# A change to a kernel

A Trainium2 kernel in raw Bass. Each change is traced through the code before it is run; then its result is given, and at the end why.

## The inputs

The reference program's inputs, by name, type and shape:

~~~text
x: float32 [32, 64, 256]
ctx_2048: float32 [32, 64, 256]
mask_BxS2_bf1: bool [32, 64]
L0_xattn_ln1_w: float32 [256]
L0_xattn_ln1_b: float32 [256]
L0_xattn_q_w: float32 [256, 256]
L0_xattn_q_b: float32 [256]
L0_xattn_k_w: float32 [256, 256]
L0_xattn_k_b: float32 [256]
L0_xattn_v_w: float32 [256, 256]
L0_xattn_v_b: float32 [256]
L0_xattn_cproj_w: float32 [256, 256]
L0_xattn_cproj_b: float32 [256]
L0_xattn_ln2_w: float32 [256]
L0_xattn_ln2_b: float32 [256]
L0_xattn_fc_w: float32 [256, 1024]
L0_xattn_fc_b: float32 [1024]
L0_xattn_proj_w: float32 [1024, 256]
L0_xattn_proj_b: float32 [256]
~~~

## The kernel

This version passes the check below. Parts that the changes do not touch are left out, as marked.

~~~python
from contextlib import ExitStack
import numpy as np
import concourse.bass as bass
from concourse import mybir
F32 = mybir.dt.float32
F32R = mybir.dt.float32r
BF16 = mybir.dt.bfloat16
U8 = mybir.dt.uint8
ALU = mybir.AluOpType
ACT = mybir.ActivationFunctionType
AX = mybir.AxisListType
P = 128
B, S, D, H = 32, 64, 256, 16
HD = D // H
INNER = 4 * D
N = B * S
KC = D // P
MB = INNER // P
GT = 256
TT = GT // P
G = N // GT
# ... lines 22 to 24 left out
SCALE = 1.0 / float(np.sqrt(np.float32(HD)))
MASKED = -(2.0 ** 100)
PARTS = 3
Q_SLOTS = (0, 0, 0, 1, 1, 2)
K_SLOTS = (0, 1, 2, 0, 1, 0)
MASK_ROW = HD * len(Q_SLOTS)
# ... lines 31 to 37 stand in the diff
    return (h % 8) * 2 + h // 8
class Group:
    def __init__(self, j, c):
        self.j, self.c = j, c
        self.slot = c % 2
    def count(self, per_group, k=0):
        const = per_group * self.c + k
        if isinstance(self.j, int):
            return 2 * per_group * self.j + const
        return self.j * (2 * per_group) + const
    def loads(self, per_load, before=0):
        const = per_load * (self.c // 2 + 1 - before)
        if isinstance(self.j, int):
            return per_load * self.j + const
        return self.j * per_load + const
    def start(self):
        return self.count(GT)
def wait(eng, sem, value):
    if isinstance(value, int) and value <= 0:
        return
    eng.wait_ge(sem, value)
def build(nc, x, ctx_t, mask, cols, cproj_b, proj_b, q_w, k_w, v_w, cproj_w, fc_w, proj_w, out):
# ... lines 60 to 62 left out
    out_rows = out.rearrange("(t p) d -> p t d", p=P)
    with ExitStack() as stack:
# ... lines 65 to 71 left out
        w_raw = {n: sb(f"w_raw_{n}", [P, KC, D]) for n in names}
        w_hi = {n: sb(f"w_hi_{n}", [P, KC, D], F32R) for n in names}
        w_lo = {n: sb(f"w_lo_{n}", [P, KC, D], F32R) for n in names}
        fc_raw = sb("fc_raw", [P, KC, INNER])
        fc_hi = sb("fc_hi", [P, KC, INNER], F32R)
        fc_lo = sb("fc_lo", [P, KC, INNER], F32R)
        proj_raw = sb("proj_raw", [P, MB, D])
        proj_hi = sb("proj_hi", [P, MB, D], F32R)
        proj_lo = sb("proj_lo", [P, MB, D], F32R)
        col = sb("col", [P, N_COLS])
        q_bias = sb("q_bias", [P, KC])
        fc_bias = sb("fc_bias", [P, MB])
# ... lines 84 to 97 left out
        ctx_in = [sb(f"ctx_in{s}", [P, KC, GT]) for s in range(2)]
        ctx_hi = sb("ctx_hi", [P, KC, GT], F32R)
        ctx_lo = sb("ctx_lo", [P, KC, GT], F32R)
# ... lines 101 to 109 left out
        q_stack = [sb(f"q_stack{s}", [P, H, GT], BF16) for s in range(2)]
        k_stack = [sb(f"k_stack{s}", [P, H, GT], BF16) for s in range(2)]
# ... lines 112 to 123 left out
        hb = [sb(f"hb{s}", [P, TT, D]) for s in range(2)]
# ... lines 125 to 132 left out
        g_hi = sb("g_hi", [P, MB, GT], F32R)
        g_lo = sb("g_lo", [P, MB, GT], F32R)
# ... lines 135 to 139 left out
        bank5 = psum("bank5", [P, 2, 256])
        bank6 = psum("bank6", [P, 2, 256])
        bank7 = psum("bank7", [P, 2, KC, P])
        n_t_ps = bank4[0:PARTS * H, 0, 0:P]
        fc_bank = [bank4, bank5, bank4, bank5]
        w_loaded = {n: sem(f"w_loaded_{n}") for n in ("q", "k", "v", "c", "fc", "proj")}
# ... lines 146 to 150 left out
        q_stacked = [sem(f"q_stacked{s}") for s in range(2)]
        k_stacked = [sem(f"k_stacked{s}") for s in range(2)]
        stored = [sem(f"stored{s}") for s in range(2)]
        idents_zeroed = sem("idents_zeroed")
        idents_ready = sem("idents_ready")
# ... lines 156 to 158 left out
        stacks_set = [sem(f"stacks_set{s}") for s in range(2)]
        v_zeroed = sem("v_zeroed")
        mask_ready = sem("mask_ready")
        vb_repeated = sem("vb_repeated")
        w_high = sem("w_high")
        w_split = sem("w_split")
        bias_summed = sem("bias_summed")
        bias_ready = sem("bias_ready")
# ... lines 167 to 177 left out
        mlp_made = sem("mlp_made")
# ... lines 179 to 182 left out
        v_even_kept = sem("v_even_kept")
# ... lines 184 to 188 left out
        gelued = sem("gelued")
# ... lines 190 to 205 left out
        v_odd_kept = sem("v_odd_kept")
# ... lines 207 to 211 left out
        g_split = sem("g_split")
        y_made = sem("y_made")
        ctx_high = sem("ctx_high")
        ctx_split = sem("ctx_split")
        rs1_made = sem("rs1_made")
        rs2_made = sem("rs2_made")
        xb_made = sem("xb_made")
        hb_made = sem("hb_made")
        k_third = sem("k_third")
# ... lines 221 to 231 stand in the diff
            for i in range(1, first):
                step(Group(0, i + 1), Group(0, i), Group(0, i - 1))
            if LOOPED:
                with eng.Fori(0, (last - first + 1) // 2) as j:
                    for c in range(2):
                        step(Group(j, c + first + 1), Group(j, c + first), Group(j, c + first - 1))
            else:
                for i in range(first, last + 1):
                    step(Group(0, i + 1), Group(0, i), Group(0, i - 1))
            for i in range(last + 1, G + 1):
                step(Group(0, i + 1) if i + 1 < G else None, Group(0, i) if i < G else None, Group(0, i - 1))
        @block.sync
        def _(sp):
            def stack_up(g, name, slots, stacks, stacked, made):
                for k in range(PARTS):
                    sp.wait_ge(made[k], g.count(1, 1))
                    for n in range(len(slots)):
                        if slots[n] == k:
                            sp.dma_start(stacks[g.slot][HD * n:HD * (n + 1), :, :]
                                         .rearrange("r (h m) t -> r h (m t)", m=KC),
                                         part[name, k][:].rearrange("p m t -> p (m t)")) \
                              .then_inc(stacked[g.slot], 16)
            def stack_mask(g):
                sp.dma_start(k_stack[g.slot][MASK_ROW:MASK_ROW + 1, :, :],
                             mask_row[0:1, bass.ds(g.start(), GT)].unsqueeze(1).broadcast_to([1, H, GT])) \
                  .then_inc(k_stacked[g.slot], 16)
            def stack_k(g):
                stack_up(g, "k", K_SLOTS, k_stack, k_stacked, (k_lead, k_second, k_third))
            def stack_q(g):
# ... lines 261 to 267 stand in the diff
            def step(a, b, c, ahead=True):
                if a is not None:
                    if c is None:
                        sp.wait_ge(stacks_set[1], 2)
                    wait(sp, shifted, a.count(4, -4))
                    stack_mask(a)
                    stack_k(a)
                    stack_q(a)
# ... lines 276 to 284 stand in the diff
                sp.dma_start(x_in[g.slot][:], x_rows[:, bass.ds(g.count(TT), TT), :]).then_inc(x_loaded[g.slot], 16)
            def load_ctx(g):
                wait(sp, ctx_split, g.count(1, -1))
                sp.dma_start(ctx_in[g.slot][:],
                             ctx_v[:, :, bass.ds(g.start(), GT)]).then_inc(ctx_loaded[g.slot], 16)
            def load_w(name, dst, w):
                sp.dma_start(dst[:], w.rearrange("(k p) n -> p k n", p=P)).then_inc(w_loaded[name], 16)
            load_ctx(Group(0, 0))
            load_w("k", w_raw["k"], k_w)
            load_x(Group(0, 0))
            load_w("v", w_raw["v"], v_w)
            sp.dma_start(col[:], cols[:, :]).then_inc(col_loaded, 16)
            load_w("q", w_raw["q"], q_w)
            sp.dma_start(mask_u8[:], mask.rearrange("(a n) -> a n", a=1)).then_inc(mask_loaded, 16)
            load_w("c", w_raw["c"], cproj_w)
            sp.dma_start(cb_rows[:], cproj_b.rearrange("(a n) -> a n", a=1).broadcast_to([P, D])).then_inc(rows_loaded, 16)
            load_w("fc", fc_raw, fc_w)
            sp.dma_start(pb_rows[:], proj_b.rearrange("(a n) -> a n", a=1).broadcast_to([P, D])).then_inc(rows_loaded, 16)
            load_ctx(Group(0, 1))
            load_x(Group(0, 1))
            load_w("proj", proj_raw, proj_w)
            first_step(Group(0, 0))
            step(Group(0, 1), Group(0, 0), None)
            if LOOPED:
                with sp.Fori(0, (G - 4) // 2) as j:
                    for c in range(2):
                        step(Group(j, c + 2), Group(j, c + 1), Group(j, c))
            else:
# ... lines 313 to 321 stand in the diff
            gp.memset(ident[:], 0.0).then_inc(idents_zeroed, 1)
            gp.memset(ident_b[:], 0.0).then_inc(idents_zeroed, 1)
            gp.memset(power[:], -0.5)
            pool.wait_ge(idents_zeroed, 2)
            for t in (ident, ident_b):
                gp.affine_select(out=t[:], in_=t[:], compare_op=ALU.not_equal, fill=1.0, base=0,
                                 pattern=[[-1, P]], channel_multiplier=1).then_inc(idents_ready, 1)
# ... lines 329 to 335 left out
            def rest_of_ctx(a):
                pool.wait_ge(ctx_loaded[a.slot], a.loads(16))
                wait(pool, v_made, a.count(1))
                pool.wait_ge(ctx_high, a.count(1, 1))
                gp.tensor_tensor(ctx_lo[:], ctx_in[a.slot][:], ctx_hi[:].bitcast(F32),
                                 ALU.subtract).then_inc(ctx_split, 1)
# ... lines 342 to 345 left out
            def x_and_bias(a):
                pool.wait_ge(x_loaded[a.slot], a.loads(16))
                wait(pool, hid_made, a.count(2, -2))
# ... lines 349 to 355 stand in the diff
                    gp.memset(v_bd[s][:], 0.0).then_inc(v_zeroed, 1)
                third(a, "k", k_second, k_stacked, 16 * LOADS_K, k_third)
                pool.wait_ge(bias_ready, 2)
                x_and_bias(a)
                third(a, "q", q_second, q_stacked, 16 * LOADS_Q, q_third)
                set_select()
            def step(a, b, c):
# ... lines 363 to 369 stand in the diff
                    third(a, "k", k_second, k_stacked, 16 * LOADS_K, k_third)
                    x_and_bias(a)
                if b is not None:
                    rest_of_o(b, 0)
                if a is not None:
                    third(a, "q", q_second, q_stacked, 16 * LOADS_Q, q_third)
                if b is not None:
# ... lines 377 to 382 stand in the diff
                if not (isinstance(g.j, int) and g.c == 0):
                    wait(pool, stacked[before.slot], before.loads(per_load))
                gp.tensor_tensor(part[n, 2][:], rest[n][:], part[n, 1][:], ALU.subtract).then_inc(made, 1)
            def row_scale(g, p):
                pool.wait_ge(var2_made, g.count(2, p + 1))
                gp.tensor_tensor(rs2[:, p:p + 1], ve2[:, p:p + 1], power[:, 0:1], ALU.pow).then_inc(rs2_made, 1)
            def keep_hidden(g, p):
                pool.wait_ge(hid_made, g.count(2, p + 1))
                if p == 0:
                    wait(pool, y_made, g.count(1, -1))
                gp.tensor_tensor(hb[g.slot][:, p, :], hid[:, p, :], pb_rows[:], ALU.add).then_inc(hb_made, 1)
            def rest_of_o(g, p):
                pool.wait_ge(o_high, g.count(2, p + 1))
                wait(pool, projected, g.count(2, p))
                gp.tensor_tensor(o_lo[:], o[:], o_hi[:].bitcast(F32), ALU.subtract).then_inc(o_split, 1)
            run_steps(pool, first_step, step)
        @block.scalar
        def _(act):
# ... lines 401 to 403 left out
            def lead(g, n, made, bank, bias, stacked, per_load, first):
                act.wait_ge(made, g.count(1, 1))
                before = Group(g.j, g.c - 1)
                if not (isinstance(g.j, int) and g.c == 0):
                    wait(act, stacked[before.slot], before.loads(per_load))
# ... lines 409 to 429 left out
            def chunk(g, m):
# ... lines 431 to 434 left out
                last.then_inc(gelued, 1)
            def high(dst, src, count):
                sc.copy(dst[:], src[:]).then_inc(count, 1)
            def high_of_ctx(a):
                act.wait_ge(ctx_loaded[a.slot], a.loads(16))
                wait(act, v_made, a.count(1))
                high(ctx_hi, ctx_in[a.slot], ctx_high)
            def keep_even_v(a, zeroed=False):
                act.wait_ge(v_made, a.count(1, 1))
                if zeroed:
                    act.wait_ge(v_zeroed, 2)
                wait(act, weighed, a.count(2, -2))
                for par in range(2):
                    last = sc.copy(
                        v_bd[a.slot][S * par:S * par + S, :, :, par, :]
                        .rearrange("p (t b) h d -> p t b h d", b=2)[:, :, 0, :, :],
                        bank6[0:S, :, :].rearrange("p t (h w d) -> p t h w d", w=2, d=HD)[:, :, :, par, :])
                last.then_inc(v_even_kept, 1)
            def high_of_z(a):
                act.wait_ge(z_turned, a.count(1, 1))
                wait(act, q_made, a.count(1))
                high(z_hi, bank1, z_high)
            def lead_k(a):
                lead(a, "k", k_made, bank0, col[:, COLS["k_b"]:COLS["k_b"] + KC], k_stacked, 16 * LOADS_K, k_lead)
            def lead_q(a):
                lead(a, "q", q_made, bank1, q_bias, q_stacked, 16 * LOADS_Q, q_lead)
            def first_step(a):
# ... lines 462 to 482 stand in the diff
                for k in range(KC):
                    w2 = col[:, COLS["ln2_w"] + k:COLS["ln2_w"] + k + 1]
                    sc.activation(fc_hi[:, k, :], fc_raw[:, k, :], ACT.Copy, scale=w2).then_inc(w_high, 1)
                act.wait_ge(idents_ready, 2)
            def step(a, b, c):
# ... lines 488 to 492 left out
                    lead_k(a)
                if b is not None:
                    keep_maxima(b, 0)
# ... lines 496 to 505 stand in the diff
                    act.wait_ge(z2_turned, c.count(1, 1))
                    wait(act, fc_made, c.count(4))
                    high(z2_hi, bank0, z2_high)
                if b is not None:
                    exp(b, 1)
# ... lines 511 to 516 stand in the diff
                    o_lead(b, 0)
                if c is not None:
                    if c.c == 0 and isinstance(c.j, int):
                        act.wait_ge(bias_ready, 3)
# ... lines 521 to 527 left out
                if b is not None and c is None:
                    act.wait_ge(w_loaded["proj"], 16)
# ... lines 530 to 532 left out
        def _(dve):
            ve = nc.vector
            def rest_of_w(name, count):
                dve.wait_ge(w_high, count)
                ve.tensor_tensor(w_lo[name][:], w_raw[name][:], w_hi[name][:].bitcast(F32),
                                 ALU.subtract).then_inc(w_split, 1)
            def carry_wait():
                ve.memset(wait_carrier[:], 0.0)
            def maxima(g, p):
                dve.wait_ge(scored, g.count(2, p + 1))
                ve.reduce_max(mx[:], scores[:, :, :].rearrange("p s (h k) -> p (s h) k", k=S),
                              AX.X).then_inc(maxed, 1)
                dve.wait_ge(maxed, g.count(2, p + 1))
                wait(dve, n_turned, g.count(2, p))
                ve.tensor_scalar(n_parts[:, 0, :], mx[:], -1.0, None, ALU.mult).then_inc(n_lead, 1)
                dve.wait_ge(n_lead, g.count(2, p + 1))
                ve.scalar_tensor_tensor(n_rest[:], mx[:], -1.0, n_parts[:, 0, :],
                                        ALU.mult, ALU.subtract).then_inc(n_left, 1)
                dve.wait_ge(n_left, g.count(2, p + 1))
                ve.tensor_copy(n_parts[:, 1, :], n_rest[:]).then_inc(n_second, 1)
                dve.wait_ge(n_second, g.count(2, p + 1))
                ve.tensor_tensor(n_parts[:, 2, :], n_rest[:], n_parts[:, 1, :], ALU.subtract).then_inc(n_split, 1)
            def hidden(g, p):
                bank = (bank1, bank5)[p]
                dve.wait_ge(projected, g.count(2, p + 1))
                dve.wait_ge(xb_made, g.count(1, 1))
                wait(dve, hb_made, g.count(2, p - 1))
                ve.tensor_tensor(hid[:, p, :], bank[:, 0, :], xb[g.slot][:, p, :], ALU.add).then_inc(hid_made, 1)
                dve.wait_ge(hid_made, g.count(2, p + 1))
                ve.bn_stats(st2[:, p, :], hid[:, p, :]).then_inc(st2_made, 1)
                dve.wait_ge(st2_made, g.count(2, p + 1))
                carry_wait()
                ve.bn_aggr(mv2[:, p, :], st2[:, p, :]).then_inc(mv2_made, 1)
                dve.wait_ge(mv2_made, g.count(2, p + 1))
                ve.tensor_scalar(ve2[:, p:p + 1], mv2[:, p, 1:2], EPS, None, ALU.add).then_inc(var2_made, 1)
            def normal2(g, p):
                dve.wait_ge(rs2_made, g.count(2, p + 1))
                wait(dve, z2_turned, g.count(1))
                ve.tensor_scalar(z2[:, p, :], hid[:, p, :], mv2[:, p, 0:1], rs2[:, p:p + 1],
                                 ALU.subtract, ALU.mult).then_inc(z2_made, 1)
            def left(g, n, lead, bank, bias, second, rest_made):
                dve.wait_ge(lead, g.count(1, 1))
                wait(dve, second, g.count(1))
                for m in range(KC):
                    last = ve.scalar_tensor_tensor(rest[n][:, m, :], bank[:, m, :], bias[:, m:m + 1],
                                                   part[n, 0][:, m, :], ALU.add, ALU.subtract)
                last.then_inc(rest_made, 1)
            def outputs(g, p):
                dve.wait_ge(weighed, g.count(2, p + 1))
                ve.reciprocal(recip[:], bank7[:, 1, :, :]).then_inc(recip_made, 1)
                dve.wait_ge(recip_made, g.count(2, p + 1))
                wait(dve, o_split, g.count(2, p))
                ve.tensor_tensor(o[:], bank7[:, 0, :, :], recip[:], ALU.mult).then_inc(o_made, 1)
            def parts_of(g, m):
                dve.wait_ge(gelued, g.count(4, m + 1))
                wait(dve, mlp_made, g.count(1))
                ve.tensor_copy(g_hi[:, 2 * m:2 * m + 2, :], gelu[:, 2 * m:2 * m + 2, :]).then_inc(g_high, 1)
# ... lines 590 to 600 stand in the diff
                    last = ve.bn_aggr(mv1[:, t, :], st1[:, t, :])
                last.then_inc(mv1_made, 1)
                dve.wait_ge(mv1_made, a.count(1, 1))
                ve.tensor_scalar(ve1[:], mv1[:, :, 1], EPS, None, ALU.add).then_inc(var1_made, 1)
            def normal1(a):
                dve.wait_ge(rs1_made, a.count(1, 1))
                wait(dve, z_turned, a.count(1))
                for t in range(TT):
                    last = ve.tensor_scalar(z[:, t, :], x_in[a.slot][:, t, :], mv1[:, t, 0:1], rs1[:, t:t + 1],
                                            ALU.subtract, ALU.mult)
                last.then_inc(z_made, 1)
            def left_k(a):
                left(a, "k", k_lead, bank0, col[:, COLS["k_b"]:COLS["k_b"] + KC], k_third, k_left)
            def left_q(a):
                left(a, "q", q_lead, bank1, q_bias, q_third, q_left)
            def keep_odd_v(a):
                dve.wait_ge(v_made, a.count(1, 1))
                wait(dve, weighed, a.count(2, -2))
                for par in range(2):
                    last = ve.tensor_copy(
                        v_bd[a.slot][S * par:S * par + S, :, :, par, :]
                        .rearrange("p (t b) h d -> p t b h d", b=2)[:, :, 1, :, :],
                        bank6[S:P, :, :].rearrange("p t (h w d) -> p t h w d", w=2, d=HD)[:, :, :, par, :])
                last.then_inc(v_odd_kept, 1)
            def rest_of_z(a):
                dve.wait_ge(z_high, a.count(1, 1))
                wait(dve, q_made, a.count(1))
# ... lines 628 to 635 stand in the diff
                ve.memset(ones_bd[:], 0.0).then_inc(ones_zeroed, 1)
                dve.wait_ge(ones_zeroed, 1)
# ... lines 638 to 700 stand in the diff
                    parts_of(c, 1)
                if b is not None:
                    outputs(b, 1)
                if c is not None:
                    parts_of(c, 2)
                    parts_of(c, 3)
# ... lines 707 to 721 stand in the diff
            mm = nc.tensor.matmul
            def three_pass(out_ap, a_hi, a_lo, b_hi, b_lo, first, last):
                mm(out_ap, a_hi, b_hi, start=first, stop=False, skip_group_check=True)
                mm(out_ap, a_lo, b_hi, start=False, stop=False, skip_group_check=True)
                return mm(out_ap, a_hi, b_lo, start=False, stop=last, skip_group_check=True)
            def by_feature(bank, name, r_hi, r_lo):
                for m in range(KC):
                    cols_m = slice(P * m, P * m + P)
                    for k in range(KC):
                        last = three_pass(bank[:, m, :], w_hi[name][:, k, cols_m], w_lo[name][:, k, cols_m],
# ... lines 732 to 738 left out
            def score(g, p):
                wait(pe, exped, g.count(4, 2 * p))
                q, k = q_stack[g.slot], k_stack[g.slot]
                for h in range(H):
                    for b in range(2):
                        rows = slice(S * (2 * p + b), S * (2 * p + b) + S)
                        last = mm(scores[S * b:S * b + S, h // 8, S * (h % 8):S * (h % 8) + S],
                                  q[:, head_pos(h), rows], k[:, head_pos(h), rows], start=True, stop=True,
                                  skip_group_check=True)
                last.then_inc(scored, 1)
# ... lines 749 to 752 left out
            def shift(g, p):
                q, k = q_stack[g.slot], k_stack[g.slot]
                pe.wait_ge(n_kept, g.count(2, p + 1))
                for s in range(2):
# ... lines 757 to 759 left out
                    for i in range(4):
                        for b in range(2):
                            rows = slice(S * (2 * p + b), S * (2 * p + b) + S)
# ... lines 763 to 782 left out
            def project(g, p, g_next):
                pe.wait_ge(o_split, g.count(2, p + 1))
                if p == 0:
                    if g_next is not None:
                        pe.wait_ge(q_left, g_next.count(1, 1))
                    bank = bank1
                else:
                    bank = bank5
                for k in range(KC):
                    last = three_pass(bank[:, 0, :], o_hi[:, k, :], o_lo[:, k, :], w_hi["c"][:, k, :],
                                      w_lo["c"][:, k, :], k == 0, k == KC - 1)
                last.then_inc(projected, 1)
# ... lines 795 to 802 left out
            def make_k(a):
                pe.wait_ge(ctx_split, a.count(1, 1))
                wait(pe, z2_split, a.count(1, -2))
                by_feature(bank0, "k", ctx_hi, ctx_lo).then_inc(k_made, 1)
            def make_v(a, t):
                if t == 0:
                    wait(pe, y_made, a.count(1, -2))
                rows = slice(P * t, P * t + P)
                for k in range(KC):
                    last = three_pass(bank6[:, t, :], ctx_hi[:, k, rows], ctx_lo[:, k, rows],
                                      w_hi["v"][:, k, :], w_lo["v"][:, k, :], t == 0 and k == 0, k == KC - 1)
                if t == TT - 1:
                    last.then_inc(v_made, 1)
            def turn_z(a):
                pe.wait_ge(z_made, a.count(1, 1))
                wait(pe, hid_made, a.count(2, -3))
                turn(bank1, z).then_inc(z_turned, 1)
            def make_q(a):
                pe.wait_ge(z_split, a.count(1, 1))
                by_feature(bank1, "q", z_hi, z_lo).then_inc(q_made, 1)
            def column_sums(out_cols, w_name_raw, vec, blocks):
                for m in range(blocks):
                    for k in range(KC):
                        last = mm(out_cols[:, m:m + 1], w_name_raw[:, k, P * m:P * m + P],
                                  col[:, COLS[vec] + k:COLS[vec] + k + 1],
                                  start=(m == 0 and k == 0), stop=(k == KC - 1), skip_group_check=True)
                last.then_inc(bias_summed, 1)
# ... lines 830 to 842 stand in the diff
                for k in range(KC):
# ... lines 844 to 871 stand in the diff
                    shift(b, 0)
                if a is not None:
                    turn_z(a)
                if b is not None:
                    score(b, 1)
                    if c is None:
                        pe.wait_ge(v_even_kept, 1)
# ... lines 879 to 884 stand in the diff
                    if a is not None:
                        pe.wait_ge(k_left, a.count(1, 1))
                    turn(bank0, z2).then_inc(z2_turned, 1)
                if b is not None:
                    shift(b, 1)
                if a is not None:
# ... lines 891 to 897 stand in the diff
                    fc_chunk(c, 1)
                if b is not None:
                    weigh(b, 1)
                if c is not None:
                    for m in (2, 3):
                        pe.wait_ge(gelued, c.count(4, m - 1))
                        fc_chunk(c, m)
                if b is not None:
# ... lines 906 to 925 stand in the diff
    import concourse.bacc as bacc
    from concourse.bass_utils import run_bass_kernel_spmd
    def by_partition(name):
        return np.asarray(inputs["L0_xattn_" + name]).reshape(-1, P).T
    def head_minor(w):
        halves = w.reshape(*w.shape[:-1], KC, P // HD, HD)
        return np.swapaxes(halves, -1, -2).reshape(w.shape)
    inputs = dict(inputs)
    for n in ("q_w", "q_b", "k_w", "k_b"):
        inputs["L0_xattn_" + n] = head_minor(np.asarray(inputs["L0_xattn_" + n]))
    arrays = {
        "x": np.asarray(inputs["x"]).reshape(N, D),
# ... lines 938 to 951 left out
~~~

## The check

Each version is built for the chip and then run in the instruction-level simulator with its race detector on. The run must end, and the outputs must be finite and agree with the reference within bounds. A version can fail by a data race, a semaphore race, a deadlock, NaN or inf, wrong values, a read of memory that it has not written, or a refusal by the build. The simulator fills memory that was never written with NaN and refuses most reads of bytes that still belong to an earlier tile. The race detector takes semaphore waits and drains, with what follows from them, as order. Queue order serves between TensorE's matmuls and transposes, except in the row-tile case below; on another engine it does not order a compute instruction's write after an earlier compute instruction's read, whatever the distance. It also counts as data races, when nothing orders them, two engines on one PSUM bank and 32-partition quadrant, reads included; two matmuls from different row tiles of one tiling mode into one bank and quadrant; and two Pool instructions in which different Q7 cores both read or both write the same 16 partitions, the cores being counted from each operand's start partition. A wait on an engine's compute instruction covers its earlier compute instructions. Most reads of SBUF or PSUM bytes last written under another tensor's name are refused, padding included.

## Change 1, to the kernel above

~~~diff
--- before.py
+++ after.py
@@ -31,7 +31,8 @@
 LOADS_Q = len(Q_SLOTS)
 LOADS_K = len(K_SLOTS) + 1
 FC_CHUNKS = MB // 2
-LOOPED = True
+LOOPED = False
+PAIR_OF_ONES = float(np.array([0x3F803F80], np.uint32).view(np.float32)[0])
 COLS = {"ln1_w": 0, "ln1_b": 2, "q_b": 4, "k_b": 6, "v_b": 8, "ln2_w": 10, "ln2_b": 12, "fc_b": 14}
 N_COLS = 14 + MB
 def head_pos(h):
@@ -221,11 +222,13 @@
         q_third = sem("q_third")
         o_split = sem("o_split")
         block = stack.enter_context(nc.Block())
-        def set_stacks(eng, s):
-            pair_of_ones = float(np.array([0x3F803F80], np.uint32).view(np.float32)[0])
-            for stacks, word in ((k_stack, 0.0), (q_stack, pair_of_ones)):
-                eng.memset(stacks[s][MASK_ROW:P, :, :].rearrange("p h t -> p (h t)").bitcast(F32), word) \
-                   .then_inc(stacks_set[s], 1)
+        def set_stack(eng, s, stacks, word):
+            eng.memset(stacks[s][MASK_ROW:P, :, :].rearrange("p h t -> p (h t)").bitcast(F32), word) \
+               .then_inc(stacks_set[s], 1)
+        def first_full(c):
+            return c.c == 0 and isinstance(c.j, int)
+        def mlp_out(t, last):
+            return bank7[:, 0, :, :].rearrange("p k t -> p (k t)") if t and last else bank6[:, t, :]
         def run_steps(eng, first_step, step, first=3, last=G - 2):
             first_step(Group(0, 0))
             step(Group(0, 1), Group(0, 0), None)
@@ -261,7 +264,7 @@
                 stack_up(g, "q", Q_SLOTS, q_stack, q_stacked, (q_lead, q_second, q_third))
             def first_step(a):
                 stack_k(a)
-                sp.wait_ge(stacks_set[0], 2)
+                sp.wait_ge(stacks_set[0], 1)
                 sp.wait_ge(mask_ready, 1)
                 stack_mask(a)
                 stack_q(a)
@@ -276,9 +279,13 @@
                     if ahead:
                         load_x(Group(a.j, a.c + 1))
                         load_ctx(Group(a.j, a.c + 1))
-                if c is not None:
+                if c is not None and b is not None:
                     sp.wait_ge(y_made, c.count(1, 1))
                     sp.dma_start(out_rows[:, bass.ds(c.count(TT), TT), :], y[c.slot][:]).then_inc(stored[c.slot], 16)
+                if b is None:
+                    for t in range(TT):
+                        sp.wait_ge(y_made, c.count(1, 1 + t))
+                        sp.dma_start(out_rows[:, c.count(TT, t), :], y[c.slot][:, t, :]).then_inc(stored[c.slot], 16)
             def load_x(g):
                 wait(sp, z_made, g.count(1, -1))
                 wait(sp, xb_made, g.count(1, -1))
@@ -313,9 +320,10 @@
                 for i in range(1, G - 3):
                     step(Group(0, i + 1), Group(0, i), Group(0, i - 1))
             for i in range(G - 3, G + 1):
-                step(Group(0, i + 1) if i + 1 < G else None, None, Group(0, i - 1), ahead=i + 2 < G)
-            for s in range(2):
-                sp.wait_ge(stored[s], 16 * (G // 2))
+                step(Group(0, i + 1) if i + 1 < G else None, Group(0, i) if i < G else None, Group(0, i - 1),
+                     ahead=i + 2 < G)
+            sp.wait_ge(stored[0], 16 * (G // 2))
+            sp.wait_ge(stored[1], 16 * (G // 2 - 1 + TT))
         @block.gpsimd
         def _(pool):
             gp = nc.gpsimd
@@ -349,7 +357,6 @@
                 gp.tensor_tensor(xb[a.slot][:], x_in[a.slot][:],
                                  c_bias[:].unsqueeze(1).broadcast_to([P, TT, D]), ALU.add).then_inc(xb_made, 1)
             def first_step(a):
-                rest_of_ctx(a)
                 pool.wait_ge(idents_ready, 2)
                 scale_1(a)
                 for s in range(2):
@@ -363,7 +370,7 @@
                 if a is not None:
                     rest_of_ctx(a)
                     scale_1(a)
-                if c is not None:
+                if c is not None and b is not None:
                     row_scale(c, 1)
                     keep_hidden(c, 1)
                 if a is not None:
@@ -377,6 +384,9 @@
                     rest_of_o(b, 1)
                     row_scale(b, 0)
                     keep_hidden(b, 0)
+                if b is not None and a is None:
+                    row_scale(b, 1)
+                    keep_hidden(b, 1)
             def third(g, n, second, stacked, per_load, made):
                 pool.wait_ge(second, g.count(1, 1))
                 before = Group(g.j, g.c - 1)
@@ -462,21 +472,21 @@
                 act.wait_ge(w_loaded["k"], 16)
                 high(w_hi["k"], w_raw["k"], w_high)
                 high_of_ctx(a)
-                act.wait_ge(w_loaded["v"], 16)
-                high(w_hi["v"], w_raw["v"], w_high)
                 act.wait_ge(w_loaded["q"], 16)
                 act.wait_ge(col_loaded, 16)
                 for k in range(KC):
                     w1 = col[:, COLS["ln1_w"] + k:COLS["ln1_w"] + k + 1]
                     last = sc.activation(w_hi["q"][:, k, :], w_raw["q"][:, k, :], ACT.Copy, scale=w1)
                 last.then_inc(w_high, 1)
+                act.wait_ge(w_loaded["v"], 16)
+                high(w_hi["v"], w_raw["v"], w_high)
                 lead_k(a)
                 high_of_z(a)
                 second(a, "k", k_left, k_second)
-                keep_even_v(a, zeroed=True)
                 act.wait_ge(bias_ready, 1)
                 lead_q(a)
                 second(a, "q", q_left, q_second)
+                keep_even_v(a, zeroed=True)
                 act.wait_ge(w_loaded["c"], 16)
                 high(w_hi["c"], w_raw["c"], w_high)
                 act.wait_ge(w_loaded["fc"], 16)
@@ -496,10 +506,8 @@
                 if b is not None:
                     exp(b, 0)
                 if a is not None:
+                    high_of_z(a)
                     second(a, "k", k_left, k_second)
-                if a is not None:
-                    keep_even_v(a, zeroed=c is None)
-                    high_of_z(a)
                 if b is not None:
                     keep_maxima(b, 1)
                 if c is not None:
@@ -511,6 +519,7 @@
                 if c is not None:
                     fetch_table(ACT.Gelu_apprx_tanh)
                 if a is not None:
+                    keep_even_v(a, zeroed=c is None)
                     lead_q(a)
                     second(a, "q", q_left, q_second)
                 if b is not None:
@@ -590,11 +599,12 @@
                 dve.wait_ge(g_high, g.count(4, m + 1))
                 ve.tensor_tensor(g_lo[:, 2 * m:2 * m + 2, :], gelu[:, 2 * m:2 * m + 2, :],
                                  g_hi[:, 2 * m:2 * m + 2, :].bitcast(F32), ALU.subtract).then_inc(g_split, 1)
-            def normal1_stats(a):
+            def stats1(a):
                 dve.wait_ge(x_loaded[a.slot], a.loads(16))
                 for t in range(TT):
                     last = ve.bn_stats(st1[:, t, :], x_in[a.slot][:, t, :])
                 last.then_inc(st1_made, 1)
+            def variance1(a):
                 dve.wait_ge(st1_made, a.count(1, 1))
                 carry_wait()
                 for t in range(TT):
@@ -628,8 +638,10 @@
                 ve.tensor_tensor(z_lo[:], bank1[:], z_hi[:].bitcast(F32), ALU.subtract).then_inc(z_split, 1)
             def first_step(a):
                 rest_of_w("k", 1)
-                normal1_stats(a)
-                rest_of_w("v", 2)
+                dve.wait_ge(ctx_high, 1)
+                ve.tensor_tensor(ctx_lo[:], ctx_in[0][:], ctx_hi[:].bitcast(F32), ALU.subtract).then_inc(ctx_split, 1)
+                stats1(a)
+                variance1(a)
                 dve.wait_ge(col_loaded, 16)
                 ve.tensor_copy(vb_rep[:], col[:, COLS["v_b"]:COLS["v_b"] + KC].unsqueeze(2)
                                .broadcast_to([P, KC, P])).then_inc(vb_repeated, 1)
@@ -638,63 +650,57 @@
                 for w in range(2):
                     ve.memset(ones_bd[S * w:S * w + S, w, :], 1.0).then_inc(ones_ready, 1)
                 normal1(a)
-                dve.wait_ge(w_high, 3)
+                dve.wait_ge(w_high, 2)
                 for k in range(KC):
                     w1 = col[:, COLS["ln1_w"] + k:COLS["ln1_w"] + k + 1]
                     last = ve.scalar_tensor_tensor(w_lo["q"][:, k, :], w_raw["q"][:, k, :], w1,
                                                    w_hi["q"][:, k, :].bitcast(F32), ALU.mult, ALU.subtract)
                 last.then_inc(w_split, 1)
-                left_k(a)
-                rest_of_z(a)
+                rest_of_w("v", 3)
                 dve.wait_ge(mask_loaded, 16)
                 ve.tensor_scalar(mask_row[:], mask_u8[:], 1.0, -MASKED, ALU.subtract,
                                  ALU.mult).then_inc(mask_ready, 1)
-                dve.wait_ge(v_zeroed, 2)
-                keep_odd_v(a)
+                left_k(a)
+                rest_of_z(a)
+                set_stack(ve, 0, k_stack, 0.0)
                 dve.wait_ge(bias_summed, 1)
                 ve.tensor_tensor(q_bias[:], bank7[:, 0, 0, 0:KC], col[:, COLS["q_b"]:COLS["q_b"] + KC],
                                  ALU.add).then_inc(bias_ready, 1)
+                left_q(a)
+                set_stack(ve, 0, q_stack, PAIR_OF_ONES)
                 dve.wait_ge(bias_summed, 2)
                 dve.wait_ge(rows_loaded, 32)
                 ve.tensor_tensor(c_bias[:], bank5[:, 0, :], cb_rows[:], ALU.add).then_inc(bias_ready, 1)
-                left_q(a)
-                set_stacks(ve, 0)
+                dve.wait_ge(v_zeroed, 2)
+                keep_odd_v(a)
+                set_stack(ve, 1, k_stack, 0.0)
+                set_stack(ve, 1, q_stack, PAIR_OF_ONES)
                 rest_of_w("c", 4)
-                for k in range(KC):
-                    w2 = col[:, COLS["ln2_w"] + k:COLS["ln2_w"] + k + 1]
-                    dve.wait_ge(w_high, 5 + k)
-                    ve.scalar_tensor_tensor(fc_lo[:, k, :], fc_raw[:, k, :], w2, fc_hi[:, k, :].bitcast(F32),
-                                            ALU.mult, ALU.subtract).then_inc(w_split, 1)
-                dve.wait_ge(bias_summed, 3)
-                ve.tensor_tensor(fc_bias[:], bank5[:, 1, 0:MB], col[:, COLS["fc_b"]:COLS["fc_b"] + MB],
-                                 ALU.add).then_inc(bias_ready, 1)
             def step(a, b, c):
-                if b is not None and c is None:
-                    normal1_stats(a)
-                    set_stacks(ve, 1)
-                if b is not None:
+                if a is not None:
+                    stats1(a)
+                if c is None or first_full(c):
                     maxima(b, 0)
-                if a is not None and c is not None:
-                    normal1_stats(a)
-                if c is not None:
+                if a is not None:
+                    variance1(a)
+                if c is not None and b is not None:
                     hidden(c, 1)
                 if a is not None:
                     normal1(a)
-                if c is not None:
+                if c is not None and b is not None:
                     normal2(c, 1)
                 if a is not None:
                     left_k(a)
-                    keep_odd_v(a)
+                    rest_of_z(a)
                 if b is not None:
                     maxima(b, 1)
                     outputs(b, 0)
-                if a is not None:
-                    rest_of_z(a)
                 if c is not None:
                     dve.wait_ge(z2_high, c.count(1, 1))
                     wait(dve, fc_made, c.count(4))
                     ve.tensor_tensor(z2_lo[:], bank0[:], z2_hi[:].bitcast(F32), ALU.subtract).then_inc(z2_split, 1)
                 if a is not None:
+                    keep_odd_v(a)
                     left_q(a)
                 if c is not None:
                     parts_of(c, 0)
@@ -707,15 +713,35 @@
                 if b is not None:
                     hidden(b, 0)
                     normal2(b, 0)
-                if c is not None:
+                if b is not None and a is None:
+                    hidden(b, 1)
+                    normal2(b, 1)
+                if a is not None and c is not None:
+                    maxima(a, 0)
+                if c is not None and b is not None:
                     dve.wait_ge(mlp_made, c.count(1, 1))
                     dve.wait_ge(hb_made, c.count(2, 2))
                     wait(dve, stored[c.slot], c.loads(16, before=1))
                     ve.tensor_tensor(y[c.slot][:], bank6[:], hb[c.slot][:], ALU.add).then_inc(y_made, 1)
-                if b is not None and c is None:
+                if b is None:
+                    dve.wait_ge(stored[c.slot], c.loads(16, before=1))
+                    for t in range(TT):
+                        dve.wait_ge(mlp_made, c.count(1, 1 + t))
+                        dve.wait_ge(hb_made, c.count(2, 1 + t))
+                        ve.tensor_tensor(y[c.slot][:, t, :], mlp_out(t, last=True), hb[c.slot][:, t, :],
+                                         ALU.add).then_inc(y_made, 1)
+                if c is None:
+                    for k in range(KC):
+                        w2 = col[:, COLS["ln2_w"] + k:COLS["ln2_w"] + k + 1]
+                        dve.wait_ge(w_high, 5 + k)
+                        ve.scalar_tensor_tensor(fc_lo[:, k, :], fc_raw[:, k, :], w2, fc_hi[:, k, :].bitcast(F32),
+                                                ALU.mult, ALU.subtract).then_inc(w_split, 1)
                     dve.wait_ge(w_high, 7)
                     ve.tensor_tensor(proj_lo[:], proj_raw[:], proj_hi[:].bitcast(F32),
                                      ALU.subtract).then_inc(w_split, 1)
+                    dve.wait_ge(bias_summed, 3)
+                    ve.tensor_tensor(fc_bias[:], bank5[:, 1, 0:MB], col[:, COLS["fc_b"]:COLS["fc_b"] + MB],
+                                     ALU.add).then_inc(bias_ready, 1)
             run_steps(dve, first_step, step)
         @block.tensor
         def _(pe):
@@ -830,13 +856,15 @@
             def first_step(a):
                 pe.wait_ge(w_split, 1)
                 make_k(a)
+                pe.wait_ge(idents_ready, 2)
+                turn_z(a)
                 pe.wait_ge(col_loaded, 16)
                 pe.wait_ge(w_loaded["q"], 16)
                 column_sums(bank7[:, 0, 0, 0:KC], w_raw["q"], "ln1_b", KC)
                 pe.wait_ge(w_split, 2)
+                make_q(a)
+                pe.wait_ge(w_split, 3)
                 make_v(a, 0)
-                pe.wait_ge(idents_ready, 2)
-                turn_z(a)
                 make_v(a, 1)
                 pe.wait_ge(w_loaded["c"], 16)
                 pe.wait_ge(vb_repeated, 1)
@@ -844,28 +872,39 @@
                     last = mm(bank5[:, 0, :], vb_rep[:, k, :], w_raw["c"][:, k, :], start=(k == 0),
                               stop=(k == KC - 1), skip_group_check=True)
                 last.then_inc(bias_summed, 1)
-                pe.wait_ge(w_split, 3)
-                make_q(a)
-                pe.wait_ge(w_loaded["fc"], 16)
-                pe.wait_ge(bias_ready, 2)
-                column_sums(bank5[:, 1, 0:MB], fc_raw, "ln2_b", MB)
+            def first_score(g):
+                pe.wait_ge(k_stacked[g.slot], g.loads(16 * LOADS_K))
+                pe.wait_ge(q_stacked[g.slot], g.loads(16 * LOADS_Q))
+                score(g, 0)
+            def mlp(g, m, t, last_group=False):
+                rows = slice(P * t, P * t + P)
+                for k in (2 * m, 2 * m + 1):
+                    last = three_pass(mlp_out(t, last_group), g_hi[:, k, rows], g_lo[:, k, rows],
+                                      proj_hi[:, k, :], proj_lo[:, k, :],
+                                      k == 0 and (t == 0 or last_group), k == MB - 1)
+                return last
             def step(a, b, c):
-                if c is None:
+                early = c is None or first_full(c)
+                if early:
+                    pe.wait_ge(v_even_kept, a.count(1))
+                    pe.wait_ge(v_odd_kept, a.count(1))
+                if c is not None and b is not None:
+                    if first_full(c):
+                        pe.wait_ge(bias_ready, 3)
+                    project(c, 1, a)
+                if a is not None:
                     make_k(a)
-                if b is not None:
-                    pe.wait_ge(k_stacked[b.slot], b.loads(16 * LOADS_K))
-                    pe.wait_ge(q_stacked[b.slot], b.loads(16 * LOADS_Q))
-                    score(b, 0)
-                if c is not None:
-                    project(c, 1, a)
-                if a is not None:
-                    if c is not None:
-                        make_k(a)
-                    make_v(a, 0)
+                if early:
+                    if c is None:
+                        pe.wait_ge(stacks_set[0], 2)
+                    first_score(b)
+                if a is not None:
+                    if early:
+                        make_v(a, 0)
                 if b is not None:
                     turn_maxima(b, 0)
                 if a is not None:
-                    make_v(a, 1)
+                    make_v(a, 1 if early else 0)
                 if b is not None:
                     if c is None:
                         pe.wait_ge(select_set, 1 + PARTS)
@@ -879,6 +918,9 @@
                         pe.wait_ge(v_odd_kept, 1)
                         pe.wait_ge(ones_ready, 2)
                     weigh(b, 0)
+                if a is not None and not early:
+                    make_v(a, 1)
+                if b is not None:
                     turn_maxima(b, 1)
                 if c is not None:
                     pe.wait_ge(z2_made, c.count(2, 2))
@@ -891,7 +933,7 @@
                     make_q(a)
                 if c is not None:
                     pe.wait_ge(z2_split, c.count(1, 1))
-                    if c.c == 0 and isinstance(c.j, int):
+                    if first_full(c):
                         pe.wait_ge(w_split, 7)
                     fc_chunk(c, 0)
                     pe.wait_ge(hid_made, c.count(2, 2))
@@ -906,20 +948,34 @@
                     if c is None:
                         pe.wait_ge(w_split, 4)
                     project(b, 0, a)
-                if c is not None:
+                if c is None:
+                    pe.wait_ge(w_loaded["fc"], 16)
+                    pe.wait_ge(bias_ready, 2)
+                    column_sums(bank5[:, 1, 0:MB], fc_raw, "ln2_b", MB)
+                elif b is not None:
                     if a is not None:
                         pe.wait_ge(v_even_kept, a.count(1, 1))
                         pe.wait_ge(v_odd_kept, a.count(1, 1))
                     else:
                         pe.wait_ge(y_made, c.count(1))
                     for m in range(FC_CHUNKS):
+                        if m == FC_CHUNKS - 1:
+                            if a is not None:
+                                first_score(a)
+                            else:
+                                pe.wait_ge(gelued, c.count(4, 4))
+                                project(b, 1, a)
                         pe.wait_ge(g_split, c.count(4, m + 1))
                         for t in range(TT):
-                            rows = slice(P * t, P * t + P)
-                            for k in (2 * m, 2 * m + 1):
-                                last = three_pass(bank6[:, t, :], g_hi[:, k, rows], g_lo[:, k, rows],
-                                                  proj_hi[:, k, :], proj_lo[:, k, :], k == 0 and t == 0, k == MB - 1)
+                            last = mlp(c, m, t)
                     last.then_inc(mlp_made, 1)
+                else:
+                    pe.wait_ge(y_made, c.count(1))
+                    for t in range(TT):
+                        for m in range(FC_CHUNKS):
+                            pe.wait_ge(g_split, c.count(4, m + 1))
+                            last = mlp(c, m, t, last_group=True)
+                        last.then_inc(mlp_made, 1)
             run_steps(pe, first_step, step)
 _INS = ("x", "ctx_t", "mask", "cols", "cproj_b", "proj_b", "q_w", "k_w", "v_w", "cproj_w", "fc_w", "proj_w")
 def kernel(**inputs):
~~~

### Trace

1. The hunks, in order.
 - Constants: `LOOPED = False`, `PAIR_OF_ONES`.
 - Helpers: `set_stacks` becomes `set_stack`; `first_full` and `mlp_out` (bank6, or bank7 for t=1 of the last group) are new.
 - Sync: `stacks_set[0]` threshold becomes 1, the last group is stored in two DMAs, final `stored` totals change.
 - Pool: first `rest_of_ctx` removed, `row_scale`/`keep_hidden` of the last group moved forward.
 - Scalar: w_hi q before v; `keep_even_v`, `high_of_z` reordered.
 - Vector: first ctx_lo, `stats1`/`variance1` split, stack, weight and bias work reordered, `maxima(a, 0)` early, last group split by t.
 - Tensor: `make_q` earlier, `first_score` early, `make_v(a, 1)` later, fc column sums moved, `project(b, 1)` early at the end, `mlp` split.

2. Trips. G = 2048/256 = 8. `run_steps` gives i=1..2, then 3..6, then 7 and 8, so every (a,b,c) = (i+1,i,i-1) occurs once. Sync gives 1..4 and 5..8. `ahead` is true at i=5 (loads group 7) and false from 6. Group 7 is the only group with b None, in slot 1. All j are 0, so `first_full(c)` means group 0 only.

3. Store counts. Slot 1 receives groups 1, 3, 5 (48) and two DMAs of group 7, total 80 = `16 * (G // 2 - 1 + TT)`. Before writing y of group 7, Vector waits `c.loads(16, before=1)` = 48. `y_made` goes to 8 and 9, and sync waits 8 and 9. Row index `c.count(TT, t)` is 14 and 15. The halves of y[1] are disjoint. Consistent.

4. Can the two producers of `ctx_split` be confused? Vector makes increment 1 after `ctx_high` 1; Pool makes increment 2 after `wait(pool, v_made, a.count(1))` = 1. `v_made` 1 comes from PE after `make_k(0)`, which waits `ctx_split` 1. Increment 2 therefore cannot precede increment 1. That same `v_made` wait protects ctx_lo from being overwritten while PE reads it.

5. Did Pool lose an order by dropping `rest_of_ctx`? `power` is set before the affine selects; `idents_ready` 2 is waited for by Pool and covers it before `scale_1`.

6. Weight counts. `w_high`: k 1, q 2, v 3, c 4, fc 5 and 6, proj 7. Vector waits 1, 2, 3, 4, 5+k, 7. `w_split` runs in the same order; PE waits 1 for k, 2 before `make_q`, 3 before `make_v`, 4 before the first `project`, 7 at the first fc. All agree.

7. First step, for cycles. PE: make_k, turn_z (needs `z_made`), column sums, make_q (needs `z_split`), make_v, c bias. Vector emits z, w_lo q and w_lo v before `left_k` and `rest_of_z`; these need `lead_k` and `high_of_z`, which ACT issues in that order after its w_hi writes. ACT's `second` needs `k_left`, already issued. `q_bias` needs `bias_summed` 1, which PE issues before make_q. Then lead_q, left_q, bias 2, `keep_odd_v` (Pool's `v_zeroed` comes earlier). Pool's `bias_ready` 2 wait precedes its third q, and Vector's bias 2 needs no third q. No cycle.

8. Stack rows. MASK_ROW = 96, so memsets touch rows 96..127 and stacked parts rows 0..95. Sync's wait of 1 must mean k_stack: Vector issues the k memset first, and increments from the one engine arrive in order. Who covers q_stack's ones? PE: `pe.wait_ge(stacks_set[0], 2)` before `first_score(0)`. Slot 1 is covered by sync's `stacks_set[1]` 2, whose mask DMA precedes `k_stacked`.

9. PE's removed first-step wait on `bias_ready` 2: does `weigh` overwrite bank7 before q_bias reads it? The first score waits `q_stacked`, which follows `lead_q`, which follows ACT's `bias_ready` 1. Closed. The fc sums in bank5 wait `bias_ready` 2 after project(0,0) in bank1; the next bank5 write, `project(0, 1)`, waits `bias_ready` 3. Closed.

10. Bank6. In step (1,0,None) `make_v(1,0)` follows waits for `v_even_kept` and `v_odd_kept` 1; in (2,1,0) they are 2. Later, e.g. (4,3,2), `make_v(4,0)` waits `y_made` 2, so y of group 1 has been read. The mlp waits for both keeps of a. ACT reads partitions 0..63 and Vector 64..127, which are different quadrants, so they do not collide under the PSUM rule. Splitting `make_v` around `weigh` keeps the one start at t=0.

11. Middle step (4,3,2), for deadlock. Group 3 was scored and its `maxima(3,0)` taken in the step before. PE does project(2,1), make_k, turn_maxima, make_v, shift, turn_z, score(3,1), weigh. Vector does hidden(2,1), normal1, left_k, rest_of_z. `rest_of_z` waits for ACT's `high_of_z`, behind exp(3,0), which needs shift(3,0). maxima(3,1) then serves turn_maxima. `keep_odd_v` needs `make_v(4,1)`, which PE issues before turn_maxima(3,1). ACT's keep follows exp(3,1). No back edge appears.

12. Early `first_score(a)` before the last mlp chunk. It needs the stacks of a, produced from left_q and second/third q, all ahead of `maxima(a, 0)` on Vector. Sync reaches stack(a) after y of c-1 only. Score overwrites the score banks after `exped` 4a, every exp of b. `maxima(a,0)` waits `n_turned` 2a before rewriting n_parts. Groups 0 and 1 score at step start through `early`; group 2 is scored at the end of (2,1,0). None is doubled or missed. The open mlp group on bank6 is untouched by the scores' tensor.

13. Step (None,7,6). `project(7,1)` writes bank5 after `gelued` 28, so ACT has finished its bank5 reads. It needs `o_split` 16: Pool's `rest_of_o(7,1)` waits `projected` 15, already issued by PE. hidden(7,0) waits `hb_made` 13 and hidden(7,1) waits 14, protecting hid. normal2 waits `z2_turned` 7. Pool handles (6,1), (7,0), (7,1); `keep_hidden(7,0)` waits `y_made` 6, before y of 6, so there is no cycle with Vector. mv2 rewrites follow Vector's own waits on `hid_made`.
 ACT's placement of the second `o_lead` is in left-out lines; the printed consumers add no dependency back to it.

14. Last step. z2 of 7 was made already (16). PE waits `y_made` 7, which puts `outputs(7,1)` before its new bank7 write. Each t starts at k=0: t=0 clears bank6, t=1 clears bank7; the output is 256 fp32 in one bank. `mlp_made` 8 lets Vector read bank6 while PE writes bank7; `mlp_made` 9 releases bank7. `hb_made` 15 and 16 match. fc chunk 1 reuses bank5 after `hid_made` 16.

15. Vector's own hazards. `stats1` may run ahead of maxima; `variance1` waits `st1_made`, and its rewrite of mv1 follows that wait, which covers the earlier normal1. The Trainium skill says that the DRAIN does not make a same-engine read-after-write safe and that the semaphore removes the stale read; `st1_made`, `mv1_made` and `hid_made` supply it.

16. Weighing. No fault was found. The riskiest new access is PE's write of bank7 in the last mlp, closed by `pe.wait_ge(y_made, c.count(1))`; next is the shared `ctx_split`, closed by Pool's `v_made` wait. The left-out lines of ACT leave some doubt. The forecast is a pass.

Verdict before the run: it passes the check (chance of passing: 82 in 100).

### Result

The version passed the check.

## Why change 1 passed

A near version failed with a data race:

~~~text
PsumBankConflict: PSUM bank conflict (core 0): PE WRITE(bank6) and the earlier DVE READ(bank6) both use PSUM bank 6, partitions 64-95, and nothing orders them: the earlier instruction is DVE instruction #29 and engine PE is only synchronized with DVE instructions through #27.
Prior Instruction I-1090 : DVE TensorCopy out=[dt.float32@v_bd0_set+65808:[[1024, 64], [512, 2], [32, 8], [1, 16]]] in=[dt.float32@bank6_set+32784:[[512, 64], [32, 16], [1, 16]]]  update:S[v_odd_kept]++1
[cut]
~~~

From that version to this one:

~~~diff
--- before.py
+++ after.py
@@ -886,5 +886,10 @@
             def step(a, b, c):
                 early = c is None or first_full(c)
+                if early:
+                    pe.wait_ge(v_even_kept, a.count(1))
+                    pe.wait_ge(v_odd_kept, a.count(1))
                 if c is not None and b is not None:
+                    if first_full(c):
+                        pe.wait_ge(bias_ready, 3)
                     project(c, 1, a)
                 if a is not None:
@@ -931,5 +936,4 @@
                     if first_full(c):
                         pe.wait_ge(w_split, 7)
-                        pe.wait_ge(bias_ready, 3)
                     fc_chunk(c, 0)
                     pe.wait_ge(hid_made, c.count(2, 2))
~~~

The riskiest place is bank6 between `keep_odd_v` of group 0 and `make_v(1, 0)`. In the passing kernel Vector ran `keep_odd_v(a)` before the second `bias_ready` increment, and PE waited `bias_ready` 2 in `first_step`. The change puts `keep_odd_v` after `left_q` and that increment, and takes PE's wait out of `first_step`. `make_v`'s own guard is `y_made` at 1 - 2 = -1, which `wait` skips.

The near version's message names Vector's TensorCopy from bank6 into `v_bd0`, the one that increments `v_odd_kept`, against a PE write; likely that write is `make_v(1, 0)`. PE was ordered only through Vector instruction #27, and the copy is #29. The version here adds `pe.wait_ge(v_odd_kept, a.count(1))`, value 1 in that step and 2 in step (2, 1, 0). The even wait does the same for ScalarE.

The rule is the check's and the PSUM page's: two engines on one bank and quadrant need an order.

Both hunks also move `bias_ready` 3 ahead of `project(0, 1)`, which writes bank5. In the near version that write likely met Vector's `fc_bias` read of bank5 unordered (a version with the bank6 waits alone was not run; the message names bank6 only).

On a chip. No chip run of this version is shown, and a pass in the simulator leaves that open.

The trace in hindsight. The forecast was right. Step 10 decided it: `v_even_kept` and `v_odd_kept` at 1, then 2, close bank6. Step 9 closes bank5 with `bias_ready` 3.

Step 12 is false in "left_q and second/third q, all ahead of `maxima(a, 0)` on Vector": only `left_q` is on Vector; `third` is a `gp.tensor_tensor` on Pool and `second` is issued by ScalarE.

The recounted values 48, 80, 28, 16, 15 and `y_made` 8 and 9 hold.

Steps 11 and 12 rested partly on left-out lines: `exp`, and the banks of `scores`. Step 13 admits the unseen `o_lead` placement. The pass settles these for the simulator.

Step 16 ranks bank7 first, although the run shows the bank6 waits to be the ones whose absence fails.

To carry over. When a reorder moves a PSUM reader behind an instruction whose semaphore used to cover it, or removes a wait, check that the next PE write to that bank is ordered, by waits or drains and what follows from them, after the reader itself or after a later compute instruction of its engine; a start-up wait whose computed value is not positive protects nothing here.
